# A change to a kernel

A Trainium2 kernel in raw Bass. Each change is traced through the code before it is run; then its result is given, and at the end why.

## The inputs

The reference program's inputs, by name, type and shape:

~~~text
L0_attn_x: float32 [1, 2048, 128]
L0_attn_Wq: float32 [128, 128]
L0_attn_Wk: float32 [128, 128]
L0_attn_Wv: float32 [128, 256]
L0_attn_Wg: float32 [128, 256]
L0_attn_Wgk1: float32 [128, 16]
L0_attn_Wgk2: float32 [16, 128]
L0_attn_bgk2: float32 [128]
L0_attn_Wo: float32 [256, 128]
L0_attn_g_norm_weight: float32 [64]
L0_ffn_Wr: float32 [128, 8]
L0_ffn_br: float32 [8]
L0_ffn_W1: float32 [8, 128, 512]
L0_ffn_b1: float32 [8, 512]
L0_ffn_W2: float32 [8, 512, 128]
L0_ffn_b2: float32 [8, 128]
~~~

## The kernel

This version passes the check below. Parts that the changes do not touch are left out, as marked.

~~~python
from contextlib import ExitStack
import concourse.bass as bass
from concourse import mybir
F32 = mybir.dt.float32
I32 = mybir.dt.int32
U32 = mybir.dt.uint32
ACT = mybir.ActivationFunctionType
ALU = mybir.AluOpType
AX_X = mybir.AxisListType.X
P = 128
HEADS = 4
EPS = 1e-5
GATE_NORMALIZER = 16.0
GROUP = 512
SAFE = 80.0
TOP = 2
AHEAD = 6
def build(nc, x, Wq, Wk, Wv, Wg, Wgk1, Wgk2, bgk2, Wo, g_norm, Wr, br, W1, b1, W2, b2, out):
    _, N, D = x.shape
    R = Wgk1.shape[1]
    DV = Wv.shape[1]
    E = Wr.shape[1]
    H = W1.shape[2]
    dk = P // HEADS
    dv = DV // HEADS
    T = N // P
    NG = N // GROUP
    TG = GROUP // P
    MID = P // 2 - 1
    HC = H // P
    DVC = DV // P
    NB = T // 2
    CAP = N + P
    ROW = D + 2
# ... lines 35 to 38 left out
    rows = nc.dram_tensor("expert_rows", [E * CAP, ROW], F32, kind="Internal").ap()
    results = nc.dram_tensor("expert_results", [TOP * N, D], F32, kind="Internal").ap()
    with ExitStack() as ctx:
        def sb(name, shape, dt=F32):
            return ctx.enter_context(nc.sbuf_tensor(name, shape, dt))
        def sem(name):
            return ctx.enter_context(nc.semaphore(name))
        x_sb = sb("x_sb", [P, T, D])
        wq_sb = sb("wq_sb", [P, P])
        wk_sb = sb("wk_sb", [P, P])
        wv_sb = sb("wv_sb", [P, DV])
        wg_sb = sb("wg_sb", [P, DV])
# ... lines 51 to 55 left out
        wr_sb = sb("wr_sb", [P, E])
        br_sb = sb("br_sb", [P, E])
# ... lines 58 to 60 left out
        b2_sb = sb("b2_sb", [P, E, D])
        ident = sb("ident", [P, P])
        causal = sb("causal", [P, P])
# ... lines 64 to 70 stand in the diff
        expert_row = sb("expert_row", [P, E])
# ... lines 72 to 74 left out
        xT = sb("xT", [P, N])
        wgk1T = sb("wgk1T", [R, P])
        wgk = sb("wgk", [P, P])
        wo_sb = sb("wo_sb", [P, DVC, D])
# ... lines 79 to 88 left out
        tile_decay = sb("tile_decay", [P, T])
        qm = sb("qm", [P, N])
        km = sb("km", [P, N])
        soft, zb = qm, km
# ... lines 93 to 109 stand in the diff
        lstd = sb("lstd", [P, 2, 1])
        rstd = sb("rstd", [P, 2, 1])
        x1T = sb("x1T", [P, 2, P])
        xr = sb("xr", [P, T, TOP, ROW])
        score = sb("score", [P, T, E])
# ... lines 115 to 118 left out
        hit = sb("hit", [P, T, E])
        so_far = sb("so_far", [P, T + 1, E])
# ... lines 121 to 123 left out
        place = sb("place", [P, T, E])
        placed = sb("placed", [P, T, TOP, E])
        slot_f = sb("slot_f", [P, T, TOP])
        slot = sb("slot", [P, T, TOP], U32)
        count = sb("count", [1, E])
# ... lines 129 to 139 left out
        xg = sb("xg", [P, AHEAD, ROW])
        w1_buf = [m[:, n * H:(n + 1) * H] for m in (km, qm) for n in range(AHEAD // 2)]
# ... lines 142 to 154 stand in the diff
        worst = sb("worst", [1, 1])
        wide_flag = sb("wide_flag", [1, 1], I32)
# ... lines 157 to 163 stand in the diff
        s_gatew = sem("gate_weights_loaded")
# ... lines 165 to 170 left out
        s_seed = sem("constants_zeroed")
        s_const = sem("constants_made")
        s_dinit = sem("vector_buffers_set")
        s_job = sem("projection_in_psum")
        s_jact = sem("act_emptied_bank")
# ... lines 176 to 193 left out
        s_flag = sem("range_flag_ready")
# ... lines 195 to 221 stand in the diff
        s_topat = sem("top_indices_found")
# ... lines 223 to 225 left out
        s_sofar = sem("running_hits_done")
# ... lines 227 to 230 left out
        s_weight = sem("weights_done")
        s_place0 = sem("places_taken")
        s_placed = sem("places_picked")
        s_slotf = sem("slots_as_float")
        s_slot = sem("slots_done")
        s_xcopy = sem("second_rows_copied")
        s_pad = sem("rows_padded")
        s_scat = sem("rows_scattered")
        s_tab = sem("table_step")
        s_table = sem("table_done")
        s_xg = [sem(f"rows_gathered{u}") for u in range(AHEAD)]
        s_w1 = [sem(f"w1_gathered{u}") for u in range(AHEAD)]
# ... lines 243 to 245 left out
        s_hb = sem("hidden_upper_in_psum")
# ... lines 247 to 253 left out
        s_ysum = [sem(f"results_loaded{g}") for g in range(NG)]
        s_acc0 = sem("first_result_added")
        s_acc = sem("second_result_added")
        s_fst = sem("final_stats")
# ... lines 258 to 263 stand in the diff
        jobs += [("wgk1T", 0, "dve"), ("wgk", 0, "dve")]
        jobs += [("z", g, "dve") for g in range(NG)]
        jobs += [("v", g, "dve") for g in range(NG)]
# ... lines 267 to 275 left out
        def bank_of(kind, g):
            return bank[at[kind, g] % 8]
        n_act = sum(j[2] == "act" for j in jobs)
# ... lines 279 to 281 left out
        def wide(ap, n):
# ... lines 283 to 298 stand in the diff
            for g in range(NG):
                sp.dma_start(x_sb[:, g * TG:(g + 1) * TG, :], x_tok[:, g * TG:(g + 1) * TG, :]).then_inc(s_x[g], 16)
            sp.dma_start(wv_sb[:, :], Wv).then_inc(s_vgw, 16)
# ... lines 302 to 306 left out
            for e in range(E):
                sp.dma_start(rows[e * CAP:(e + 1) * CAP, :].rearrange("(n p) c -> p n c", p=P),
                             pad_row[:, :].unsqueeze(1).to_broadcast([P, CAP // P, ROW])).then_inc(s_pad, 16)
            sp.dma_start(w2_sb[:, :, :].rearrange("p e (j d) -> p e j d", d=D),
# ... lines 311 to 328 stand in the diff
                sp.dma_start(ysum[:, g * TG:(g + 1) * TG, :],
                             results[g * GROUP * TOP:(g + 1) * GROUP * TOP, :].rearrange("(t p k) d -> p t (k d)", p=P, k=TOP)).then_inc(s_ysum[g], 16)
            for g in range(NG):
                sp.wait_ge(s_result, (g + 1) * TG)
                sp.dma_start(out_tok[:, g * TG:(g + 1) * TG, :], result[:, g * TG:(g + 1) * TG, :]).then_inc(s_stored, 16)
            sp.wait_ge(s_stored, 16 * NG)
        @block.gpsimd
        def _(pool):
# ... lines 337 to 350 stand in the diff
                                     base=0, pattern=[[1, P]], channel_multiplier=-1))
            const(pool.affine_select(out=before[:, :], in_=before[:, :], compare_op=ALU.is_ge, fill=0.0,
                                     base=-1, pattern=[[1, P]], channel_multiplier=-1))
            def count_up(ap, pattern, base, channel):
                const(pool.iota(ap, pattern=pattern, base=base, channel_multiplier=channel,
# ... lines 356 to 362 stand in the diff
            count_up(slot_id[:, :], [[1, SLOTS]], 0, 0)
            count_up(xr[:, :, :, ROW - 1], [[TOP * P, T], [1, TOP]], 0, TOP)
            for g in range(NG):
# ... lines 366 to 368 left out
                pool.wait_ge(s_jact, emptied(at["k", g])[1])
                pool.tensor_tensor(km[:, c], kT[:, c], ek[:, g % 2, :], ALU.mult).then_inc(s_km, 1)
# ... lines 371 to 405 stand in the diff
                    pool.wait_ge(s_out[u], (i // 3) * 16)
                pool.tensor_copy(dest[:, u:u + 1], xg[:, i % AHEAD, ROW - 1:ROW]).then_inc(s_dest, 1)
                pool.wait_ge(s_dest, i + 1)
                pool.wait_ge(s_yw, i + 1)
                pool.indirect_dma_start(out=results[:, :], in_=yw[:, u, :], in_offset=None,
                                        bounds_check=TOP * N - 1, oob_is_err=False,
                                        out_offset=bass.IndirectOffsetOnAxis(ap=dest[:, u:u + 1], axis=0)
# ... lines 413 to 418 stand in the diff
            act.dma_start(wgk2_sb[:, :], Wgk2).then_inc(s_gatew, 16)
# ... lines 420 to 455 left out
            for g in range(NG + 1):
# ... lines 457 to 460 left out
                if g < NG:
# ... lines 462 to 468 stand in the diff
            with act.If(too_wide):
                act.wait_ge(s_kc, NG)
                act.wait_ge(s_qc, NG)
# ... lines 472 to 487 stand in the diff
                act.activation(lstd[:, b, :], mv[:, b, 1:2], ACT.Ln, bias=eps_sb[:, :]).then_inc(s_lstd, 1)
                act.wait_ge(s_lstd, t + 1)
                if t >= 2:
                    act.wait_ge(s_x1, t - 1)
# ... lines 492 to 530 stand in the diff
                if not peeled or i >= 3:
                    act.wait_ge(s_hb, i - 2)
                act.activation(xgT[:, u, :], bank[7][:, 0:P], ACT.Copy).then_inc(s_gT, 1)
            def hidden_lower(i, u, peeled):
# ... lines 535 to 538 left out
                for j in range(HC // 2):
                    act.activation(hT[:, u, j, :], bank[2 * u][:, j * P:(j + 1) * P], ACT.Relu,
                                   bias=b1_sb[:, bass.ds(e * HC + j, 1)]).then_inc(s_hTa, 1)
# ... lines 542 to 547 left out
            for g in range(NG):
                t = slice(g * TG, (g + 1) * TG)
                act.wait_ge(s_fmv, (g + 1) * TG)
# ... lines 551 to 556 stand in the diff
            dve.memset(ones[:, :], 1.0).then_inc(s_dinit, 1)
# ... lines 558 to 564 stand in the diff
            for g in range(NG):
                dve.wait_ge(s_job, at["xT", g] + 1)
                dve.tensor_copy(xT[:, g * GROUP:(g + 1) * GROUP], bank_of("xT", g)).then_inc(s_jdve, 1)
# ... lines 568 to 580 left out
            def log_decays(g):
# ... lines 582 to 585 left out
                dve.wait_ge(s_jdve, emptied(at["z", g])[1])
# ... lines 587 to 593 stand in the diff
                if g >= 2:
                    dve.wait_ge(s_eq, 2 * (g - 1))
                dve.tensor_tensor(tiles(dist[:, g % 2, :]), cg, wide(cg[:, :, MID], P), ALU.subtract).then_inc(s_dist0, 1)
# ... lines 597 to 631 left out
            with dve.If(too_wide):
# ... lines 633 to 652 left out
                dve.memset(qm[:, :], 1.0 / dk).then_inc(s_turn, 1)
                dve.memset(km[:, :], 1.0).then_inc(s_turn, 1)
# ... lines 655 to 663 stand in the diff
                dve.bn_stats(stats[:, b, :], res[:, b, :]).then_inc(s_st, 1)
                dve.wait_ge(s_st, t + 1)
# ... lines 666 to 707 stand in the diff
                for t in (2 * b, 2 * b + 1):
                    dve.max(top8[:, t, :], score[:, t, :]).then_inc(s_top, 1)
# ... lines 710 to 726 left out
            def weigh(b):
                tt = slice(2 * b, 2 * b + 2)
                dve.wait_ge(s_egap, b + 1)
                dve.tensor_scalar(wsum[:, tt], egap[:, tt], 1.0, None, ALU.add).then_inc(s_wsum, 1)
                dve.wait_ge(s_wsum, b + 1)
# ... lines 732 to 740 stand in the diff
                dve.wait_ge(s_place0, b + 1)
                for k in range(TOP):
                    dve.tensor_tensor(placed[:, tt, k, :], hot[:, tt, k, :], place[:, tt, :], ALU.mult).then_inc(s_placed, 1)
                dve.wait_ge(s_placed, TOP * (b + 1))
                dve.tensor_reduce(slot_f[:, tt, :], placed[:, tt, :, :], AX_X, ALU.add).then_inc(s_slotf, 1)
# ... lines 746 to 784 stand in the diff
                ins.then_inc(s_tab, 1)
                dve.wait_ge(s_tab, step[0])
# ... lines 787 to 824 left out
            for i in range(SLOTS):
                if i + 1 < SLOTS:
                    es[i + 1] = hidden_upper(i + 1, (i + 1) % 3, True)
# ... lines 828 to 835 stand in the diff
                for n in range(g * TG, (g + 1) * TG):
                    dve.bn_stats(fstats[:, n, :], acc[:, n, :]).then_inc(s_fst, 1)
# ... lines 838 to 848 stand in the diff
            def job(kind, g):
                i = at[kind, g]
# ... lines 851 to 866 left out
                elif kind == "span":
                    pe.wait_ge(s_widest, 1)
                    last = nc.tensor.transpose(b[0:1, 0:P], widest[:, :], ident[:, :])
                elif kind == "wgk":
                    pe.wait_ge(*emptied(at["wgk1T", 0]))
                    last = mm(b[:, 0:P], wgk1T[:, :], wgk2_sb[:, :], start=True, stop=True)
                elif kind == "z":
                    pe.wait_ge(*emptied(at["xT", g]))
                    pe.wait_ge(*emptied(at["wgk", 0]))
                    last = mm(b[:, :], wgk[:, :], xT[:, c], start=True, stop=True)
                elif kind in ("q", "k"):
# ... lines 878 to 890 stand in the diff
            pe.wait_ge(s_jact, n_act)
# ... lines 892 to 894 left out
            with pe.If(too_wide):
                with pe.Fori(0, dv) as v:
                    turn = v * V_STEPS + 1
                    pe.wait_ge(s_turn, turn + 1)
                    for t in range(T):
                        last = mm(bank[t // TG][:, (t % TG) * P:(t % TG + 1) * P],
                                  v_col[:, t, :, :].rearrange("p h k -> p (h k)"), ident[:, :], start=True, stop=True)
# ... lines 902 to 908 stand in the diff
            def scores(t):
                g = t // TG
# ... lines 911 to 915 left out
                if t:
                    pe.wait_ge(s_aT, t)
                for h in range(HEADS):
# ... lines 919 to 1014 stand in the diff
                pe.wait_ge(s_xg[i % AHEAD], (i // AHEAD + 1) * 16)
# ... lines 1016 to 1071 left out
~~~

## The check

Each version is built for the chip and then run in the instruction-level simulator with its race detector on. The run must end, and the outputs must be finite and agree with the reference within bounds. A version can fail by a data race, a semaphore race, a deadlock, NaN or inf, wrong values, a read of memory that it has not written, or a refusal by the build. The simulator fills memory that was never written with NaN and refuses most reads of bytes that still belong to an earlier tile. The race detector takes semaphore waits and drains, with what follows from them, as order. Queue order serves between TensorE's matmuls and transposes, except in the row-tile case below; on another engine it does not order a compute instruction's write after an earlier compute instruction's read, whatever the distance. It also counts as data races, when nothing orders them, two engines on one PSUM bank and 32-partition quadrant, reads included; two matmuls from different row tiles of one tiling mode into one bank and quadrant; and two Pool instructions in which different Q7 cores both read or both write the same 16 partitions, the cores being counted from each operand's start partition. A wait on an engine's compute instruction covers its earlier compute instructions. Most reads of SBUF or PSUM bytes last written under another tensor's name are refused, padding included.

## Change 1, to the kernel above

~~~diff
--- before.py
+++ after.py
@@ -64,7 +64,8 @@
         keep = sb("keep", [P, P], I32)
         before = sb("before", [P, P])
         ones = sb("ones", [P, P])
-        head_mask = sb("head_mask", [P, HEADS, dv])
+        head_pick = sb("head_pick", [P, HEADS])
+        block_ones = sb("block_ones", [P, P])
         seg = sb("seg", [P, GROUP])
         eps_sb = sb("eps_sb", [P, 1])
         expert_id = sb("expert_id", [P, E])
@@ -93,17 +94,15 @@
         qc = sb("qc", [P, N])
         kc = sb("kc", [P, N])
         v_sb = sb("v_sb", [P, T, DV])
-        gate = sb("gate", [P, T, DV])
+        gate = sb("gate", [P, DVC, N])
         aT = sb("aT", [P, 2, HEADS, P])
         kcT = sb("kcT", [P, 2, P])
         state = sb("state", [P, 2, DV])
-        state_bd = sb("state_bd", [P, 2, HEADS, dv])
-        sq = sb("sq", [P, 2, DV])
-        ms = sb("ms", [P, 2, HEADS])
-        lrms = sb("lrms", [P, 2, HEADS])
-        rrms = sb("rrms", [P, 2, HEADS])
-        og = sb("og", [P, 2, DV])
-        oT = sb("oT", [P, 2, DVC, P])
+        sq = sb("sq", [P, 2, DVC, P])
+        lrms = sb("lrms", [P, DVC, P])
+        rrms = sb("rrms", [P, 2, DVC, P])
+        rgate = sb("rgate", [P, 2, DVC, P])
+        ogT = sb("ogT", [P, 2, DVC, P])
         res = sb("res", [P, 2, D])
         stats = sb("stats", [P, 2, 6])
         mv = sb("mv", [P, 2, 2])
@@ -142,13 +141,14 @@
         xgT, yb, yw = (kT[:, 3 * D * n:3 * D * (n + 1)].rearrange("p (u d) -> p u d", d=D) for n in range(3))
         hT = gT[:, 0:3 * H].rearrange("p (u j t) -> p u j t", j=HC, t=P)
         dest = sb("dest", [P, 3], U32)
-        ysum = gate[:, :, :]
+        ysum = gate[:, :, :].rearrange("p c n -> p (c n)").rearrange("p (t d) -> p t d", d=TOP * D)
         assert DV == TOP * D
         acc = xT[:, :].rearrange("p (t d) -> p t d", d=D)
         fstats = sb("fstats", [P, T, 6])
         fmv = sb("fmv", [P, T, 2])
         flog = sb("flog", [P, T])
         frstd = sb("frstd", [P, T])
+        fshift = sb("fshift", [P, T])
         result = x_sb
         span = sb("span", [P, 2, T])
         widest = sb("widest", [P, 1])
@@ -157,7 +157,6 @@
         decay, outer, states, q_states = qm, km, kc, kc
         v_col = xr[:, :, 0, 0:D].rearrange("p t (h k) -> p t h k", k=dk)
         v_heads = v_sb[:, :, :].rearrange("p t (h v) -> p t h v", v=dv)
-        head_pick = head_mask[:, :, 0]
         psum = ctx.enter_context(nc.psum_tensor("psum", [P, 8, 512], F32))
         bank = [psum[:, i, :] for i in range(8)]
         s_x = [sem(f"x_loaded{g}") for g in range(NG)]
@@ -195,27 +194,22 @@
         s_turn = sem("general_path_turn")
         s_a = sem("scores_in_psum")
         s_aT = sem("scores_masked")
-        s_kt = sem("kc_transposed")
+        s_act_bank = sem("act_bank_written")
+        s_dve_bank = sem("dve_bank_written")
         s_kcT = sem("kc_copied")
-        s_kv = sem("state_update_in_psum")
         s_state = sem("state_updated")
-        s_bd = sem("state_expanded")
         s_o = sem("o_in_psum")
         s_sq = sem("o_squared")
-        s_ms = sem("square_sum_done")
         s_lrms = sem("log_rms_done")
         s_rr = sem("rrms_done")
+        s_rg = sem("gate_over_rms_done")
         s_og = sem("o_gated")
-        s_ot = sem("o_transposed")
-        s_oT = sem("oT_copied")
-        s_y = sem("shared_bank_written")
         s_res = sem("residual_done")
         s_st = sem("stats_done")
         s_mv = sem("mean_var_done")
         s_lstd = sem("log_std_done")
         s_rstd = sem("rstd_done")
         s_x1 = sem("x1_done")
-        s_xt = sem("x1_transposed")
         s_x1T = sem("x1T_copied")
         s_score = sem("score_kept")
         s_top = sem("top8_found")
@@ -258,6 +252,7 @@
         s_fmv = sem("final_mean_var")
         s_flog = sem("final_log")
         s_frs = sem("final_rstd")
+        s_fshift = sem("final_shift")
         s_result = sem("result_done")
         s_stored = sem("stored")
         jobs = [("xT", g, "dve") for g in range(NG)]
@@ -283,16 +278,13 @@
             return ap.unsqueeze(2).to_broadcast([ap.shape[0], ap.shape[1], n])
         V_STEPS = 5 + 2 * NG
         V_END = 1 + dv * V_STEPS
-        AGE_RES, AGE_X1T, AGE_ROUTE, AGE_SCORE = 4, 5, 6, 7
-        ROUNDS = T + AGE_SCORE + 2
+        AGE_O, AGE_GATE, AGE_OUT, AGE_X1T, AGE_ROUTE, AGE_PLACE = 1, 2, 3, 4, 5, 6
+        ROUNDS = T + AGE_PLACE
+        def at_age(i, age):
+            return i - age if 0 <= i - age < T else None
         def batch_at(i, lag):
             t = i - lag
             return t // 2 if 0 <= t < T and t % 2 else None
-        def shared_write(i):
-            return (0 <= i - 3 < T or 0 <= i - AGE_ROUTE < T or batch_at(i, AGE_SCORE + 1) is not None
-                    or i == ROUNDS - 1)
-        def shared_upto(i):
-            return sum(shared_write(n) for n in range(i + 1))
         block = ctx.enter_context(nc.Block())
         @block.sync
         def _(sp):
@@ -311,18 +303,19 @@
                          W2.rearrange("e (j p) d -> p e j d", p=P)).then_inc(s_w2, 16)
             sp.dma_start(b2_sb[:, :, :], b2.partition_broadcast(P)).then_inc(s_w2, 16)
             sp.wait_ge(s_table, 1)
-            sp.wait_ge(s_scat, 16 * T * TOP)
             for i in range(SLOTS):
                 u = i % AHEAD
                 e = sp.value_load(table[0:1, 0, i:i + 1], min_val=0, max_val=E - 1)
                 r = sp.value_load(table[0:1, 1, i:i + 1], min_val=0, max_val=E * CAP - P)
                 if i >= AHEAD:
+                    sp.wait_ge(s_hb, i - AHEAD + 1)
+                sp.dma_start(w1_buf[u], W1[bass.ds(e, 1), :, :].rearrange("a p h -> p (a h)")).then_inc(s_w1[u], 16)
+                if i == 0:
+                    sp.wait_ge(s_scat, 16 * T * TOP)
+                if i >= AHEAD:
                     sp.wait_ge(s_yw, i - AHEAD + 1)
                     sp.wait_ge(s_dest, i - AHEAD + 1)
                 sp.dma_start(xg[:, u, :], rows[bass.ds(r, P), :]).then_inc(s_xg[u], 16)
-                if i >= AHEAD:
-                    sp.wait_ge(s_hb, i - AHEAD + 1)
-                sp.dma_start(w1_buf[u], W1[bass.ds(e, 1), :, :].rearrange("a p h -> p (a h)")).then_inc(s_w1[u], 16)
             for u in range(3):
                 sp.wait_ge(s_out[u], 16 * (SLOTS // 3))
             for g in range(NG):
@@ -337,14 +330,15 @@
             pool.memset(ident[:, :], 0.0).then_inc(s_seed, 1)
             pool.memset(causal[:, :], 1.0).then_inc(s_seed, 1)
             pool.memset(before[:, :], 1.0).then_inc(s_seed, 1)
-            pool.memset(head_mask[:, :, :], 0.0).then_inc(s_seed, 1)
+            pool.memset(head_pick[:, :], 0.0).then_inc(s_seed, 1)
+            pool.memset(block_ones[:, :], 0.0).then_inc(s_seed, 1)
             pool.memset(pad_row[:, :], 0.0).then_inc(s_seed, 1)
             n = [0]
             def const(ins):
                 n[0] += 1
                 ins.then_inc(s_const, 1)
                 pool.wait_ge(s_const, n[0])
-            pool.wait_ge(s_seed, 5)
+            pool.wait_ge(s_seed, 6)
             const(pool.affine_select(out=ident[:, :], in_=ident[:, :], compare_op=ALU.not_equal, fill=1.0,
                                      base=0, pattern=[[-1, P]], channel_multiplier=1))
             const(pool.affine_select(out=causal[:, :], in_=causal[:, :], compare_op=ALU.is_ge, fill=0.0,
@@ -356,7 +350,9 @@
                                 allow_small_or_imprecise_dtypes=True))
             count_up(pad_row[:, ROW - 1:ROW], [[1, 1]], TOP * N, 1)
             for h in range(HEADS):
-                const(pool.memset(head_mask[h * dk:(h + 1) * dk, h, :], 1.0))
+                const(pool.memset(head_pick[h * dk:(h + 1) * dk, h:h + 1], 1.0))
+            for c in range(P // dv):
+                const(pool.memset(block_ones[c * dv:(c + 1) * dv, c * dv:(c + 1) * dv], 1.0))
             count_up(expert_id[:, :], [[1, E]], 0, 0)
             count_up(expert_row[:, :], [[CAP, E]], 0, 0)
             count_up(full_tiles[:, :, :], [[0, E], [P, T]], 0, 0)
@@ -371,35 +367,32 @@
                 pool.wait_ge(s_km, g + 1)
                 pool.wait_ge(s_small, 3 * (g + 1))
                 pool.tensor_tensor(tiles(kc[:, c]), tiles(km[:, c]), wide(er[:, t], P), ALU.mult).then_inc(s_kc, 1)
-            def expand_state(t):
-                pool.wait_ge(s_state, t)
-                if t >= 3:
-                    pool.wait_ge(s_o, t - 2)
-                pool.tensor_tensor(state_bd[:, t % 2, :, :],
-                                   state[:, (t - 1) % 2, :].rearrange("p (h v) -> p h v", v=dv),
-                                   head_mask[:, :, :], ALU.mult).then_inc(s_bd, 1)
-            def copy_row(t):
-                pool.wait_ge(s_x1, t + 1)
-                pool.tensor_copy(xr[:, t, 1, 0:D], xr[:, t, 0, 0:D]).then_inc(s_xcopy, 1)
-            def scatter_rows(b):
-                pool.wait_ge(s_slot, b + 1)
-                pool.wait_ge(s_weight, b + 1)
-                pool.wait_ge(s_xcopy, 2 * (b + 1))
-                if b == 0:
-                    pool.wait_ge(s_pad, 16 * E)
-                for t in (2 * b, 2 * b + 1):
-                    for k in range(TOP):
-                        pool.indirect_dma_start(out=rows[:, :], in_=xr[:, t, k, :], in_offset=None,
-                                                out_offset=bass.IndirectOffsetOnAxis(ap=slot[:, t, k:k + 1], axis=0)
-                                                ).then_inc(s_scat, 16)
+            def gate_over_rms(t):
+                pool.wait_ge(s_rr, t + 1)
+                if t >= 2:
+                    pool.wait_ge(s_og, t - 1)
+                pool.tensor_tensor(rgate[:, t % 2, :, :], rrms[:, t % 2, :, :], gate[:, :, t * P:(t + 1) * P],
+                                   ALU.mult).then_inc(s_rg, 1)
+            def scatter_rows(t):
+                for k in range(TOP):
+                    pool.indirect_dma_start(out=rows[:, :], in_=xr[:, t, k, :], in_offset=None,
+                                            out_offset=bass.IndirectOffsetOnAxis(ap=slot[:, t, k:k + 1], axis=0)
+                                            ).then_inc(s_scat, 16)
+            pool.wait_ge(s_pad, 16 * E)
+            pool.wait_ge(s_jact, n_act)
             for i in range(ROUNDS + 1):
-                if 0 < i < T:
-                    expand_state(i)
-                if 0 <= i - AGE_RES < T:
-                    copy_row(i - AGE_RES)
-                b = batch_at(i, AGE_SCORE + 2)
+                t = at_age(i, AGE_GATE)
+                if t is not None:
+                    gate_over_rms(t)
+                b = batch_at(i, AGE_PLACE)
                 if b is not None:
-                    scatter_rows(b)
+                    pool.wait_ge(s_slot, b + 1)
+                    pool.wait_ge(s_weight, b + 1)
+                    pool.wait_ge(s_xcopy, 2 * (b + 1))
+                    scatter_rows(2 * b)
+                b = batch_at(i, AGE_PLACE + 1)
+                if b is not None:
+                    scatter_rows(2 * b + 1)
             def scatter_results(i, u, peeled):
                 pool.wait_ge(s_xg[i % AHEAD], (i // AHEAD + 1) * 16)
                 if not peeled or i >= 3:
@@ -413,6 +406,10 @@
                                         ).then_inc(s_out[u], 16)
             for i in range(SLOTS):
                 scatter_results(i, i % 3, True)
+            for g in range(NG):
+                t = slice(g * TG, (g + 1) * TG)
+                pool.wait_ge(s_ysum[g], 16)
+                pool.tensor_tensor(acc[:, t, :], ysum[:, t, 0:D], xr[:, t, 0, 0:D], ALU.add).then_inc(s_acc0, 1)
         @block.scalar
         def _(act):
             act.dma_start(wgk1_sb[:, :], Wgk1).then_inc(s_gatew, 16)
@@ -462,7 +459,7 @@
                     take_qk(g)
             for g in range(2 * NG):
                 act.wait_ge(s_job, at["g", g] + 1)
-                act.activation(gate[:, 2 * g:2 * g + 2, :], bank_of("g", g).rearrange("p (t v) -> p t v", v=DV),
+                act.activation(gate[:, g % DVC, g // DVC * GROUP:(g // DVC + 1) * GROUP], bank_of("g", g),
                                ACT.Silu).then_inc(s_jact, 1)
             act.wait_ge(s_flag, 1)
             too_wide = act.value_load(wide_flag[0:1, 0:1], min_val=0, max_val=1)
@@ -472,16 +469,22 @@
                 act.preload_act_table_set("natural_log_exp_and_others")
                 act.activation(decay[:, :], gT[:, :], ACT.Exp, scale=1 / GATE_NORMALIZER).then_inc(s_turn, 1)
             act.preload_act_table_set("natural_log_exp_and_others")
+            def inverse_rms(t):
+                act.activation(lrms[:, :, :], bank[6][:, 256:512].rearrange("p (c t) -> p c t", t=P), ACT.Ln,
+                               bias=eps_sb[:, :], scale=1.0 / dv).then_inc(s_lrms, 1)
+                act.wait_ge(s_lrms, t + 1)
+                if t >= 2:
+                    act.wait_ge(s_rg, t - 1)
+                act.activation(rrms[:, t % 2, :, :], lrms[:, :, :], ACT.Exp, scale=-0.5).then_inc(s_rr, 1)
+            def copy_kcT(t):
+                act.activation(kcT[:, t % 2, :], bank[6][:, 0:P], ACT.Copy).then_inc(s_kcT, 1)
             def copy_x1T(t):
-                act.wait_ge(s_xt, t + 1)
                 if t >= 2:
-                    act.wait_ge(s_y, shared_upto(t - 2 + AGE_ROUTE))
-                act.activation(x1T[:, t % 2, :], bank[7][:, 0:P], ACT.Copy).then_inc(s_x1T, 1)
-            def copy_kcT(t):
-                act.wait_ge(s_kt, t + 1)
-                if t >= 2:
-                    act.wait_ge(s_kv, t - 1)
-                act.activation(kcT[:, t % 2, :], bank[6][:, 0:P], ACT.Copy).then_inc(s_kcT, 1)
+                    act.wait_ge(s_dve_bank, t - 2 + AGE_ROUTE)
+                act.activation(x1T[:, t % 2, :], bank[6][:, P:2 * P], ACT.Copy).then_inc(s_x1T, 1)
+            def copy_row(t):
+                act.wait_ge(s_x1, t + 1)
+                act.activation(xr[:, t, 1, 0:D], xr[:, t, 0, 0:D], ACT.Copy).then_inc(s_xcopy, 1)
             def inverse_std(t):
                 b = t % 2
                 act.wait_ge(s_mv, t + 1)
@@ -492,39 +495,20 @@
                 act.activation(rstd[:, b, :], lstd[:, b, :], ACT.Exp, scale=-0.5).then_inc(s_rstd, 1)
             def square_o(t):
                 act.wait_ge(s_o, t + 1)
-                if t >= 2:
-                    act.wait_ge(s_ms, t - 1)
-                act.activation(sq[:, t % 2, :], bank[4 + t % 2][:, 0:DV], ACT.Square).then_inc(s_sq, 1)
-            def inverse_rms(t):
-                b = t % 2
-                act.wait_ge(s_ms, t + 1)
-                act.activation(lrms[:, b, :], ms[:, b, :], ACT.Ln, bias=eps_sb[:, :], scale=1.0 / dv).then_inc(s_lrms, 1)
-                act.wait_ge(s_lrms, t + 1)
-                if t >= 2:
-                    act.wait_ge(s_og, HEADS * (t - 1))
-                act.activation(rrms[:, b, :], lrms[:, b, :], ACT.Exp, scale=-0.5).then_inc(s_rr, 1)
-            def copy_oT(t):
-                act.wait_ge(s_ot, t + 1)
-                if t >= 2:
-                    act.wait_ge(s_y, shared_upto(t - 2 + 3))
-                act.activation(oT[:, t % 2, :, :], bank[6][:, 0:DV].rearrange("p (c t) -> p c t", t=P),
-                               ACT.Copy).then_inc(s_oT, 1)
+                act.activation(sq[:, t % 2, :, :], bank[4 + t % 2][:, 0:DV].rearrange("p (c t) -> p c t", t=P),
+                               ACT.Square).then_inc(s_sq, 1)
             for i in range(ROUNDS):
-                if 0 <= i - AGE_ROUTE < T:
-                    copy_x1T(i - AGE_ROUTE)
-                if i < T:
-                    copy_kcT(i)
-                if 0 <= i - AGE_RES < T:
-                    inverse_std(i - AGE_RES)
-                if 0 <= i - 1 < T:
-                    square_o(i - 1)
-                    inverse_rms(i - 1)
-                b = batch_at(i, AGE_SCORE)
+                b = batch_at(i, AGE_PLACE)
                 if b is not None:
                     act.wait_ge(s_gap, b + 1)
                     act.activation(egap[:, 2 * b:2 * b + 2], gap[:, 2 * b:2 * b + 2], ACT.Exp).then_inc(s_egap, 1)
-                if 0 <= i - 2 < T:
-                    copy_oT(i - 2)
+                if i <= T - 1 + AGE_X1T:
+                    act.wait_ge(s_act_bank, i + 1)
+                for age, stage in ((AGE_GATE, inverse_rms), (0, copy_kcT), (AGE_X1T, copy_x1T),
+                                   (AGE_OUT, inverse_std), (AGE_X1T, copy_row), (AGE_O, square_o)):
+                    t = at_age(i, age)
+                    if t is not None:
+                        stage(t)
             act.wait_ge(s_table, 1)
             def copy_rows(i, u, peeled):
                 act.wait_ge(s_gt, i + 1)
@@ -551,6 +535,11 @@
                 act.activation(flog[:, t], fmv[:, t, 1], ACT.Ln, bias=eps_sb[:, :]).then_inc(s_flog, 1)
                 act.wait_ge(s_flog, g + 1)
                 act.activation(frstd[:, t], flog[:, t], ACT.Exp, scale=-0.5).then_inc(s_frs, 1)
+                act.wait_ge(s_frs, g + 1)
+                act.wait_ge(s_fshift, g + 1)
+                for n in range(g * TG, (g + 1) * TG):
+                    act.activation(result[:, n, :], acc[:, n, :], ACT.Identity, bias=fshift[:, n:n + 1],
+                                   scale=frstd[:, n:n + 1]).then_inc(s_result, 1)
         @block.vector
         def _(dve):
             dve.memset(seg[:, :], 1.0).then_inc(s_dinit, 1)
@@ -558,7 +547,8 @@
             dve.memset(aT[:, :, :, :], 0.0).then_inc(s_dinit, 1)
             dve.memset(eps_sb[:, :], EPS).then_inc(s_dinit, 1)
             dve.memset(so_far[:, 0, :], 0.0).then_inc(s_dinit, 1)
-            dve.wait_ge(s_dinit, 5)
+            dve.memset(state[:, :, :], 0.0).then_inc(s_dinit, 1)
+            dve.wait_ge(s_dinit, 6)
             dve.memset(seg[:, 0::P], 0.0).then_inc(s_dinit, 1)
             dve.wait_ge(s_const, 2)
             dve.tensor_copy(keep[:, :], causal[:, :]).then_inc(s_dinit, 1)
@@ -587,7 +577,7 @@
                 dve.scalar_tensor_tensor(gT[:, c], zb[:, c], 0.0, soft[:, c], ALU.min, ALU.subtract).then_inc(s_g, 1)
                 dve.wait_ge(s_g, g + 1)
                 if g == 0:
-                    dve.wait_ge(s_dinit, 7)
+                    dve.wait_ge(s_dinit, 8)
                 dve.tensor_tensor_scan(cum[:, c], seg[:, :], gT[:, c], 0.0, ALU.mult, ALU.add).then_inc(s_cum, 1)
                 dve.wait_ge(s_cum, g + 1)
                 dve.tensor_tensor(rest[:, t], cg[:, :, P - 1], cg[:, :, MID], ALU.subtract).then_inc(s_rest, 1)
@@ -655,9 +645,30 @@
                 dve.memset(kc[:, :], 0.0).then_inc(s_turn, 1)
                 dve.tensor_copy(keep[:, :], ident[:, :]).then_inc(s_turn, 1)
                 dve.wait_ge(s_turn, V_END + 4)
+            def mask_scores(t):
+                dve.wait_ge(s_a, t + 1)
+                if t >= 2:
+                    dve.wait_ge(s_o, t - 1)
+                dve.copy_predicated(aT[:, t % 2, :, :], keep[:, :].unsqueeze(1).to_broadcast([P, HEADS, P]),
+                                    psum[:, 0:HEADS, 0:P]).then_inc(s_aT, 1)
             def residual(t):
-                b = t % 2
-                dve.tensor_tensor(res[:, b, :], bank[4 + (t + 1) % 2][:, 0:D], x_sb[:, t, :], ALU.add).then_inc(s_res, 1)
+                dve.tensor_tensor(res[:, t % 2, :], bank[7][:, 256:256 + D], x_sb[:, t, :], ALU.add).then_inc(s_res, 1)
+            def update_state(t):
+                if t >= 2:
+                    dve.wait_ge(s_o, t)
+                if t:
+                    dve.wait_ge(s_state, HEADS * t)
+                for h in range(HEADS):
+                    r = slice(h * dk, (h + 1) * dk)
+                    v = slice(h * dv, (h + 1) * dv)
+                    if t == 0:
+                        ins = dve.tensor_copy(state[r, 0, v], bank[7][r, v])
+                    else:
+                        ins = dve.scalar_tensor_tensor(state[r, t % 2, v], state[r, (t - 1) % 2, v], tile_decay[r, t:t + 1],
+                                                       bank[7][r, v], ALU.mult, ALU.add)
+                    ins.then_inc(s_state, 1)
+            def take_score(t):
+                dve.tensor_tensor(score[:, t, :], bank[7][:, 384:384 + E], br_sb[:, :], ALU.add).then_inc(s_score, 1)
             def mean_var(t):
                 b = t % 2
                 dve.wait_ge(s_res, t + 1)
@@ -666,42 +677,15 @@
                 if t >= 2:
                     dve.wait_ge(s_x1, t - 1)
                 dve.bn_aggr(mv[:, b, :], stats[:, b, :]).then_inc(s_mv, 1)
+            def gate_o(t):
+                dve.wait_ge(s_rg, t + 1)
+                dve.tensor_tensor(ogT[:, t % 2, :, :], bank[4 + t % 2][:, 0:DV].rearrange("p (c t) -> p c t", t=P),
+                                  rgate[:, t % 2, :, :], ALU.mult).then_inc(s_og, 1)
             def normalize(t):
                 b = t % 2
                 dve.wait_ge(s_rstd, t + 1)
                 dve.tensor_scalar(xr[:, t, 0, 0:D], res[:, b, :], mv[:, b, 0:1], rstd[:, b, :],
                                   ALU.subtract, ALU.mult).then_inc(s_x1, 1)
-            def mask_scores(t):
-                dve.wait_ge(s_a, t + 1)
-                if t >= 2:
-                    dve.wait_ge(s_o, t - 1)
-                dve.copy_predicated(aT[:, t % 2, :, :], keep[:, :].unsqueeze(1).to_broadcast([P, HEADS, P]),
-                                    psum[:, 0:HEADS, 0:P]).then_inc(s_aT, 1)
-            def update_state(t):
-                dve.wait_ge(s_kv, t + 1)
-                if t >= 2:
-                    dve.wait_ge(s_bd, t - 1)
-                if t == 0:
-                    dve.tensor_copy(state[:, 0, :], bank[7][:, 0:DV]).then_inc(s_state, 1)
-                else:
-                    dve.wait_ge(s_state, t)
-                    dve.scalar_tensor_tensor(state[:, t % 2, :], state[:, (t - 1) % 2, :], tile_decay[:, t:t + 1],
-                                             bank[7][:, 0:DV], ALU.mult, ALU.add).then_inc(s_state, 1)
-            def square_sum(t):
-                dve.wait_ge(s_sq, t + 1)
-                if t >= 2:
-                    dve.wait_ge(s_lrms, t - 1)
-                dve.tensor_reduce(ms[:, t % 2, :], sq[:, t % 2, :].rearrange("p (h v) -> p h v", v=dv), AX_X, ALU.add).then_inc(s_ms, 1)
-            def gate_o(t):
-                dve.wait_ge(s_rr, t + 1)
-                if t >= 2:
-                    dve.wait_ge(s_ot, t - 1)
-                for h in range(HEADS):
-                    v = slice(h * dv, (h + 1) * dv)
-                    dve.scalar_tensor_tensor(og[:, t % 2, v], bank[4 + t % 2][:, v], rrms[:, t % 2, h:h + 1],
-                                             gate[:, t, v], ALU.mult, ALU.mult).then_inc(s_og, 1)
-            def take_score(t):
-                dve.tensor_tensor(score[:, t, :], bank[4 + (t + AGE_ROUTE) % 2][:, P:P + E], br_sb[:, :], ALU.add).then_inc(s_score, 1)
             def choose(b):
                 tt = slice(2 * b, 2 * b + 2)
                 dve.wait_ge(s_score, 2 * b + 2)
@@ -732,9 +716,9 @@
                 dve.reciprocal(xr[:, tt, 0, D], wsum[:, tt]).then_inc(s_w1st, 1)
                 dve.wait_ge(s_w1st, b + 1)
                 dve.tensor_tensor(xr[:, tt, 1, D], egap[:, tt], xr[:, tt, 0, D], ALU.mult).then_inc(s_weight, 1)
-            def take_places(b, i):
+            def take_places(b):
                 tt = slice(2 * b, 2 * b + 2)
-                dve.tensor_tensor(place[:, tt, :], bank[4 + (i - 1) % 2][:, 256:256 + 2 * E].rearrange("p (t e) -> p t e", e=E),
+                dve.tensor_tensor(place[:, tt, :], bank[7][:, 400:400 + 2 * E].rearrange("p (t e) -> p t e", e=E),
                                   expert_row[:, :].unsqueeze(1).to_broadcast([P, 2, E]), ALU.add).then_inc(s_place0, 1)
             def find_slots(b):
                 tt = slice(2 * b, 2 * b + 2)
@@ -746,39 +730,31 @@
                 dve.wait_ge(s_slotf, b + 1)
                 dve.tensor_copy(slot[:, tt, :], slot_f[:, tt, :]).then_inc(s_slot, 1)
             dve.wait_ge(s_router, 32)
-            dve.wait_ge(s_const, 13)
-            for i in range(ROUNDS + 1):
-                if shared_write(i - 1):
-                    dve.wait_ge(s_y, shared_upto(i - 1))
-                    if 0 <= i - AGE_RES < T:
-                        residual(i - AGE_RES)
-                    if 0 <= i - AGE_SCORE < T:
-                        take_score(i - AGE_SCORE)
-                    b = batch_at(i, AGE_SCORE + 2)
-                    if b is not None:
-                        take_places(b, i)
-                    if i == ROUNDS:
-                        dve.tensor_copy(count[:, :], bank[4 + (i - 1) % 2][0:1, 320:320 + E]).then_inc(s_tab, 1)
-                if 0 <= i - AGE_RES < T:
-                    mean_var(i - AGE_RES)
+            dve.wait_ge(s_const, 15)
+            for i in range(ROUNDS):
                 if i < T:
                     mask_scores(i)
-                if 0 <= i - 1 < T:
-                    update_state(i - 1)
-                    square_sum(i - 1)
-                b = batch_at(i, AGE_SCORE)
+                if i:
+                    dve.wait_ge(s_dve_bank, i)
+                for age, stage in ((AGE_OUT, residual), (AGE_O, update_state), (AGE_ROUTE, take_score)):
+                    t = at_age(i, age)
+                    if t is not None:
+                        stage(t)
+                placing = batch_at(i, AGE_PLACE)
+                if placing is not None:
+                    take_places(placing)
+                if i == ROUNDS - 1:
+                    dve.tensor_copy(count[:, :], bank[7][0:1, 432:432 + E]).then_inc(s_tab, 1)
+                if placing is not None:
+                    weigh(placing)
+                    find_slots(placing)
+                for age, stage in ((AGE_OUT, mean_var), (AGE_GATE, gate_o), (AGE_OUT, normalize)):
+                    t = at_age(i, age)
+                    if t is not None:
+                        stage(t)
+                b = batch_at(i, AGE_ROUTE)
                 if b is not None:
                     choose(b)
-                if 0 <= i - AGE_RES < T:
-                    normalize(i - AGE_RES)
-                if 0 <= i - 1 < T:
-                    gate_o(i - 1)
-                b = batch_at(i, AGE_SCORE + 1)
-                if b is not None:
-                    weigh(b)
-                b = batch_at(i, AGE_SCORE + 2)
-                if b is not None:
-                    find_slots(b)
             step = [1]
             def chain(ins):
                 step[0] += 1
@@ -828,8 +804,6 @@
                 weighted(i, i % 3, es.pop(i), True)
             for g in range(NG):
                 t = slice(g * TG, (g + 1) * TG)
-                dve.wait_ge(s_ysum[g], 16)
-                dve.tensor_tensor(acc[:, t, :], ysum[:, t, 0:D], xr[:, t, 0, 0:D], ALU.add).then_inc(s_acc0, 1)
                 dve.wait_ge(s_acc0, g + 1)
                 dve.tensor_tensor(acc[:, t, :], acc[:, t, :], ysum[:, t, D:2 * D], ALU.add).then_inc(s_acc, 1)
                 dve.wait_ge(s_acc, g + 1)
@@ -838,11 +812,9 @@
                 for n in range(g * TG, (g + 1) * TG):
                     dve.wait_ge(s_fst, n + 1)
                     dve.bn_aggr(fmv[:, n, :], fstats[:, n, :]).then_inc(s_fmv, 1)
-            for g in range(NG):
+                dve.wait_ge(s_fmv, (g + 1) * TG)
                 dve.wait_ge(s_frs, g + 1)
-                for n in range(g * TG, (g + 1) * TG):
-                    dve.tensor_scalar(result[:, n, :], acc[:, n, :], fmv[:, n, 0:1], frstd[:, n:n + 1],
-                                      ALU.subtract, ALU.mult).then_inc(s_result, 1)
+                dve.scalar_tensor_tensor(fshift[:, t], fmv[:, t, 0], -1.0, frstd[:, t], ALU.mult, ALU.mult).then_inc(s_fshift, 1)
         @block.tensor
         def _(pe):
             mm = nc.tensor.matmul
@@ -878,13 +850,15 @@
                     if g == 0:
                         pe.wait_ge(s_projw, 32)
                     last = mm(b[:, :], (wq_sb if kind == "q" else wk_sb)[:, :], xT[:, c], start=True, stop=True)
-                else:
+                elif kind == "v":
                     if g == 0:
                         pe.wait_ge(s_vgw, 32)
-                    w = wv_sb if kind == "v" else wg_sb
                     for u in range(2):
                         t = 2 * g + u
-                        last = mm(b[:, u * DV:(u + 1) * DV], xT[:, t * P:(t + 1) * P], w[:, :], start=True, stop=True)
+                        last = mm(b[:, u * DV:(u + 1) * DV], xT[:, t * P:(t + 1) * P], wv_sb[:, :], start=True, stop=True)
+                else:
+                    m, n = g % DVC, g // DVC
+                    last = mm(b[:, :], wg_sb[:, m * P:(m + 1) * P], xT[:, n * GROUP:(n + 1) * GROUP], start=True, stop=True)
                 last.then_inc(s_job, 1)
             for kind, g, _ in jobs:
                 job(kind, g)
@@ -902,7 +876,7 @@
                     last.then_inc(s_turn, 1)
                     pe.wait_ge(s_turn, turn + 3 + 2 * NG)
                     for t in range(T):
-                        last = mm(bank[4][:, t * HEADS:(t + 1) * HEADS], q_states[:, t * P:(t + 1) * P], head_pick,
+                        last = mm(bank[4][:, t * HEADS:(t + 1) * HEADS], q_states[:, t * P:(t + 1) * P], head_pick[:, :],
                                   start=True, stop=True)
                     last.then_inc(s_turn, 1)
                 pe.wait_ge(s_turn, V_END + 4)
@@ -919,96 +893,85 @@
                     r = slice(h * dk, (h + 1) * dk)
                     last = mm(bank[h][:, 0:P], km[r, c], qm[r, c], start=True, stop=True)
                 last.then_inc(s_a, 1)
+            def act_bank_read(i):
+                for s, age in ((s_kcT, 0), (s_lrms, AGE_GATE), (s_x1T, AGE_X1T)):
+                    t = at_age(i, age)
+                    if t is not None:
+                        pe.wait_ge(s, t + 1)
+            def dve_bank_read(i):
+                for s, age, steps in ((s_state, AGE_O, HEADS), (s_res, AGE_OUT, 1), (s_score, AGE_ROUTE, 1)):
+                    t = at_age(i, age)
+                    if t is not None:
+                        pe.wait_ge(s, steps * (t + 1))
+                b = batch_at(i, AGE_PLACE)
+                if b is not None:
+                    pe.wait_ge(s_place0, b + 1)
             def transpose_kc(t):
+                return nc.tensor.transpose(bank[6][:, 0:P], kc[:, t * P:(t + 1) * P], ident[:, :])
+            def sum_squares(t):
+                pe.wait_ge(s_sq, t + 1)
+                return mm(bank[6][:, 256:512], block_ones[:, :], sq[:, t % 2, :, :].rearrange("p c t -> p (c t)"),
+                          start=True, stop=True)
+            def transpose_x1(t):
+                pe.wait_ge(s_x1, t + 1)
+                return nc.tensor.transpose(bank[6][:, P:2 * P], xr[:, t, 0, 0:D], ident[:, :])
+            def update(t):
+                return mm(bank[7][:, 0:DV], kcT[:, t % 2, :], v_sb[:, t, :], start=True, stop=True)
+            def project_out(t):
+                pe.wait_ge(s_og, t + 1)
+                for c in range(DVC):
+                    last = mm(bank[7][:, 256:256 + D], ogT[:, t % 2, c, :], wo_sb[:, c, :], start=(c == 0), stop=(c == DVC - 1))
+                return last
+            def route(t):
+                return mm(bank[7][:, 384:384 + E], x1T[:, t % 2, :], wr_sb[:, :], start=True, stop=True)
+            def rank(b):
+                pe.wait_ge(s_sofar, 2 * b + 2)
+                mm(bank[7][:, 400:400 + 2 * E], before[:, :], hit[:, 2 * b:2 * b + 2, :].rearrange("p t e -> p (t e)"),
+                   start=True, stop=False)
+                return mm(bank[7][:, 400:400 + 2 * E], ones[:, :], so_far[:, 2 * b:2 * b + 2, :].rearrange("p t e -> p (t e)"),
+                          start=False, stop=True)
+            def attend(t):
+                b = bank[4 + t % 2]
+                pe.wait_ge(s_aT, t + 1)
+                if t >= 2:
+                    pe.wait_ge(s_og, t - 1)
                 if t:
-                    pe.wait_ge(s_kcT, t)
-                if t >= 3:
-                    pe.wait_ge(s_oT, t - 2)
-                nc.tensor.transpose(bank[6][:, 0:P], kc[:, t * P:(t + 1) * P], ident[:, :]).then_inc(s_kt, 1)
-            def update(t, i):
-                pe.wait_ge(s_kcT, t + 1)
-                if 0 <= i - 1 - AGE_X1T < T:
-                    pe.wait_ge(s_x1T, i - AGE_X1T)
-                if t:
-                    pe.wait_ge(s_state, t)
-                mm(bank[7][:, 0:DV], kcT[:, t % 2, :], v_sb[:, t, :], start=True, stop=True).then_inc(s_kv, 1)
-            def shared_read(i):
-                if 0 <= i - 3 < T:
-                    pe.wait_ge(s_res, i - 3 + 1)
-                if 0 <= i - AGE_ROUTE < T:
-                    pe.wait_ge(s_score, i - AGE_ROUTE + 1)
-                n = batch_at(i, AGE_SCORE + 1)
-                if n is not None:
-                    pe.wait_ge(s_place0, n + 1)
-            def attend(t, i):
-                b = bank[4 + t % 2]
-                if t >= 2:
-                    pe.wait_ge(s_og, HEADS * (t - 1))
-                shared_read(i - 1)
-                if t:
-                    pe.wait_ge(s_bd, t)
-                    mm(b[:, 0:DV], qc[:, t * P:(t + 1) * P], state_bd[:, t % 2, :, :].rearrange("p h v -> p (h v)"),
-                       start=True, stop=True, skip_group_check=True)
-                pe.wait_ge(s_aT, t + 1)
+                    pe.wait_ge(s_state, HEADS * t)
+                    for c in range(DVC):
+                        mm(b[:, c * P:(c + 1) * P], state[:, (t - 1) % 2, c * P:(c + 1) * P], qc[:, t * P:(t + 1) * P],
+                           start=(c == 0), stop=True, skip_group_check=True)
                 for h in range(HEADS):
-                    last = mm(b[:, h * dv:(h + 1) * dv], aT[:, t % 2, h, :], v_sb[:, t, h * dv:(h + 1) * dv],
-                              start=(t == 0 and h == 0), stop=True, skip_group_check=True)
+                    c, r = h // DVC, (h % DVC) * dv
+                    last = mm(b[r:r + dv, c * P:(c + 1) * P], v_sb[:, t, h * dv:(h + 1) * dv], aT[:, t % 2, h, :],
+                              start=(t == 0 and c == 0), stop=True, skip_group_check=True)
                 last.then_inc(s_o, 1)
-            def transpose_o(t):
-                pe.wait_ge(s_og, HEADS * (t + 1))
-                pe.wait_ge(s_kcT, min(t + 3, T))
-                if t + 2 >= T:
-                    pe.wait_ge(s_oT, t)
-                for c in range(DVC):
-                    last = nc.tensor.transpose(bank[6][:, c * P:(c + 1) * P], og[:, t % 2, c * P:(c + 1) * P], ident[:, :])
-                last.then_inc(s_ot, 1)
-            def project_out(t, b):
-                pe.wait_ge(s_oT, t + 1)
-                for c in range(DVC):
-                    last = mm(b[:, 0:D], oT[:, t % 2, c, :], wo_sb[:, c, :], start=(c == 0), stop=(c == DVC - 1))
-                return last
-            def route(t, b):
-                pe.wait_ge(s_x1T, t + 1)
-                return mm(b[:, P:P + E], x1T[:, t % 2, :], wr_sb[:, :], start=True, stop=True)
-            def rank(n, b):
-                pe.wait_ge(s_sofar, 2 * n + 2)
-                mm(b[:, 256:256 + 2 * E], before[:, :], hit[:, 2 * n:2 * n + 2, :].rearrange("p t e -> p (t e)"),
-                   start=True, stop=False)
-                return mm(b[:, 256:256 + 2 * E], ones[:, :], so_far[:, 2 * n:2 * n + 2, :].rearrange("p t e -> p (t e)"),
-                          start=False, stop=True)
-            def transpose_x1(t, i):
-                pe.wait_ge(s_x1, t + 1)
-                if i - 1 < T:
-                    pe.wait_ge(s_state, i)
-                if t:
-                    pe.wait_ge(s_x1T, t)
-                nc.tensor.transpose(bank[7][:, 0:P], xr[:, t, 0, 0:D], ident[:, :]).then_inc(s_xt, 1)
             pe.wait_ge(s_wo2, 1)
             pe.wait_ge(s_router, 32)
             for i in range(ROUNDS):
                 if i < T:
                     scores(i)
-                    transpose_kc(i)
-                if 0 <= i - 1 < T:
-                    update(i - 1, i)
-                    attend(i - 1, i)
-                if 0 <= i - 2 < T:
-                    transpose_o(i - 2)
-                if shared_write(i):
-                    b = bank[4 + i % 2]
-                    shared_read(i - 2)
-                    if 0 <= i - 3 < T:
-                        last = project_out(i - 3, b)
-                    if 0 <= i - AGE_ROUTE < T:
-                        last = route(i - AGE_ROUTE, b)
-                    n = batch_at(i, AGE_SCORE + 1)
-                    if n is not None:
-                        last = rank(n, b)
+                if i <= T - 1 + AGE_X1T:
+                    if i:
+                        act_bank_read(i - 1)
+                    for age, stage in ((0, transpose_kc), (AGE_GATE, sum_squares), (AGE_X1T, transpose_x1)):
+                        t = at_age(i, age)
+                        if t is not None:
+                            last = stage(t)
+                    last.then_inc(s_act_bank, 1)
+                if i:
+                    dve_bank_read(i - 1)
+                    for age, stage in ((AGE_O, update), (AGE_OUT, project_out), (AGE_ROUTE, route)):
+                        t = at_age(i, age)
+                        if t is not None:
+                            last = stage(t)
+                    b = batch_at(i, AGE_PLACE)
+                    if b is not None:
+                        last = rank(b)
                     if i == ROUNDS - 1:
-                        last = mm(b[:, 320:320 + E], ones[:, :], so_far[:, T, :], start=True, stop=True)
-                    last.then_inc(s_y, 1)
-                if 0 <= i - AGE_X1T < T:
-                    transpose_x1(i - AGE_X1T, i)
+                        last = mm(bank[7][:, 432:432 + E], ones[:, :], so_far[:, T, :], start=True, stop=True)
+                    last.then_inc(s_dve_bank, 1)
+                if at_age(i, AGE_O) is not None:
+                    attend(i - AGE_O)
             pe.wait_ge(s_table, 1)
             pe.wait_ge(s_w2, 32)
             def transpose_rows(i, u, peeled):
~~~

### Trace

1. The diff, in order:
 - Tensors: `head_mask` becomes `head_pick` and `block_ones`; `gate` becomes [P, DVC, N]; `state_bd`, `ms`, `og`, `oT` go; `rgate`, `ogT`, `fshift` come; `ysum` is a view of `gate`.
 - Semaphores: `s_kt`, `s_kv`, `s_bd`, `s_ms`, `s_ot`, `s_oT`, `s_y`, `s_xt` go; `s_act_bank`, `s_dve_bank`, `s_rg`, `s_fshift` come.
 - Ages become O 1, GATE 2, OUT 3, X1T 4, ROUTE 5, PLACE 6, with ROUNDS = T + 6.
 - SP: W1 loads move ahead of the scatter wait.
 - Pool: new constants, gate over rms, per-tile scatters, first final add.
 - ACT: bank 6 stages, row copy, final result.
 - DVE: bank 7 stages, per-head state, gating.
 - PE: transposed g projection, two round-based banks, transposed attend.

2. Constants. Seeds are `ident`, `causal`, `before`, `head_pick`, `block_ones`, `pad_row`: six, matching `wait_ge(s_seed, 6)`. The const calls are 3 selects, `pad_row` 1, heads 4, block_ones P//dv = 2 (taking dv = 64), then five count-ups: 15, matching `wait_ge(s_const, 15)`. The added `state` memset gives `s_dinit` 6, then seg 7 and keep 8; the scan waits for 8. All counts agree.

3. The g projection. For g = 0, 1, 2, `m, n = g % DVC, g // DVC` gives (0,0), (1,0), (0,1). ACT stores into `gate[:, g % DVC, g // DVC * GROUP:...]`, the same place. `s_vgw` is now waited only in the v branch; the g jobs' position in the list is left out, but v jobs follow z directly. Nothing printed is wrong here.

4. Attend and PSUM bits. For t = 0, heads 0 and 1 start in rows 0–63 and 64–127, clearing the whole bank in their quadrants. Heads 2 and 3 write columns 128:256 with clear bits, so they overwrite. For t > 0 the c = 0 state matmul clears all four quadrants, c = 1 overwrites, and the heads then add. This is the clear-by-bank-and-quadrant rule of the Trainium skill's PSUM page. K is 128 throughout, so no second row tile is involved. Off-diagonal `state` blocks are zero from the memset, and `state[r, ..., v]` fills only the diagonal ones. The result is [v, token], as `block_ones`, `gate` and `ogT` expect.

5. State reuse. `update_state(t)` writes slot t % 2, last read by attend(t−1); `wait_ge(s_o, t)` covers that, and `wait_ge(s_state, HEADS * t)` covers the preceding DVE reads. The instruction has one PSUM input and equal start quadrants. Legal.

6. Does PE rewrite bank 6 or 7 while it is being read? `act_bank_read(i - 1)` waits for `s_kcT`, `s_lrms` and `s_x1T`; `dve_bank_read(i - 1)` waits for `s_state` in HEADS steps, `s_res`, `s_score` and `s_place0`. Each bank has one reading engine, which begins after `s_act_bank` i+1 or `s_dve_bank` i. Columns 0:256, 256:384, 384, 400 and 432 are disjoint for E up to 16. The banks are guarded.

7. Single-buffer `lrms`: is Ln(t) ordered after Exp(t−1)? ACT round t+2 waits for `s_act_bank`, and PE's `sum_squares(t)` waited for `s_sq` t+1. That increment comes from the last ACT instruction of round t+1, later than Exp(t−1). Ordered. For `sq[t % 2]`, ACT round t+1 waits for `s_act_bank` t+2, which is past `sum_squares(t-2)` in PE round t. Ordered too.

8. `res[t % 2]` in `residual(t)`, DVE round t+3, has no own wait. DVE waits for `s_dve_bank` t+3, and PE in that round passed `transpose_x1(t-1)` with `wait_ge(s_x1, t)`. That covers normalize(t−2). `ogT` is safe likewise: `s_dve_bank` t+2 is past `project_out(t-2)`.

9. Now the operands PE reads that ACT writes. The old `update` had `wait_ge(s_kcT, t + 1)` and the old `route` had `wait_ge(s_x1T, t + 1)`; both are gone. The replacement is `act_bank_read(i - 1)`, which sits under `if i <= T - 1 + AGE_X1T:`, that is i ≤ T+3.
 - `update(t)` runs in round t+1, at most T. `act_bank_read(t)` waits for `s_kcT` t+1. Covered.
 - `route(t)` runs in round t+5. For t = 0, round 5 calls `act_bank_read(4)`, whose age-4 tile is 0, so `s_x1T` ≥ 1. Covered.
 - For t = T−2, round T+3 calls `act_bank_read(T+2)`, waiting for `s_x1T` ≥ T−1. Covered.
 - For t = T−1, round T+4 fails the condition. `act_bank_read(T+3)`, the only call that would wait for `s_x1T` ≥ T, never runs.

10. Could another wait close it for T−1? `transpose_x1(T-1)` goes out in PE round T+3 and raises `s_act_bank` to T+4. ACT round T+3 then runs `copy_x1T(T-1)`, writing `x1T[:, (T-1) % 2, :]`. PE continues with its bank 7 work of round T+3, `route(T-2)` and the `rank` of the batch, then enters round T+4. There `dve_bank_read(T+3)` evaluates: age 1 gives T+2, none; age 3 gives T, none; age 5 gives T−2, so `s_score` ≥ T−1; age 6 gives T−3, odd since T = 4·NG, so `s_place0` for that batch. Both increments come from DVE round T+3, in `take_score(T-2)` and `take_places`.

11. Do those DVE instructions follow the ACT copy? In DVE round T+3 they wait for `s_dve_bank` T+3, raised by PE's round T+3 bank 7 matmul, which waited for nothing from that ACT copy. The `s_egap` wait in `weigh` comes after `take_places`, and the matching ACT exp precedes `copy_x1T(T-1)` anyway. DVE round T+2's `normalize(T-1)` waited for an ACT `rstd` of round T+2, also earlier. `attend` does not run at T+4, and the next place PE's bank 7 work reaches is `route(T-1)` with

 `mm(bank[7][:, 384:384 + E], x1T[:, t % 2, :], wr_sb[:, :], ...)`.

 Nothing makes PE wait for the write of that x1T slot. The slot holds tile T−3 until the copy lands. The engines run independently except through semaphores, as the Trainium skill's architecture overview states, so this is an unordered write and read of SBUF.

12. Remaining places. Scatters wait for `s_slot`, `s_weight` and `s_xcopy`. The final loop goes DVE `s_fmv`, ACT `s_frs`, DVE `s_fshift`, ACT result: no cycle. Within the rounds every wait points to an earlier round or an earlier stage of the same one; for example `sum_squares(i-2)` needs ACT's round i−1. No hang appears.

13. Weighing. One fault stands: the last tile's router matmul reads `x1T` with no order against ACT's copy. It needs no special input, since the missing wait is fixed by the loop bounds. In time the copy would probably land first, because the DVE round trip is longer, so values may well be right; but a detector that accepts only waits and drains, with what follows from them, as order between two engines should report the pair. Forecast: a data race on `x1T` in round T+4.

Verdict before the run: it fails with a data race (chance of passing: 5 in 100).

### Result

The version failed with a data race.

~~~text
RaceCondition: Single-core race (core 0)
READ(x1T) without proper synchronization with prior op WRITE(x1T) which is Activation instruction #190, but this READ is only synchronized with Activation instructions through #187.
Prior Instruction I-2234 : ACT Activation wait:S[dve_bank_written]>=18 out=[dt.float32@x1T_set+128:[[256, 128], [1, 128]]] in=[dt.float32@psum_set+3200:[[4096, 128], [1, 128]], 0, 1, 0] func=ActivationFunctionType.Copy  update:S[x1T_copied]++1
Current Instruction I-6458 :  PE Matmult wait:S[places_taken]>=7 out=[dt.float32@psum_set+3968:[[4096, 128], [1, 8]]] in=[dt.float32@wr_sb_set:[[8, 128], [1, 8]], dt.float32@x1T_set+128:[[256, 128], [1, 128]]] start_tensor_calc=True stop_tensor_calc=True tile_size=(128, 128) tile_position=(0, 0)  update:S[dve_bank_written]++1
~~~

## Trying a fix

Step 9 found it. T is 16, so `S[dve_bank_written]>=18` marks `copy_x1T(15)`, and `S[places_taken]>=7` marks PE round 20, where `route(15)` reads slot 1, `x1T_set+128`. A repair can put `s_x1T` before that read; `route` covers every tile without depending on the bank guard.

~~~diff
--- before.py
+++ after.py
@@ -924,4 +924,5 @@
                 return last
             def route(t):
+                pe.wait_ge(s_x1T, t + 1)
                 return mm(bank[7][:, 384:384 + E], x1T[:, t % 2, :], wr_sb[:, :], start=True, stop=True)
             def rank(b):
~~~

The wait orders each router matmul after the ACT copy it reads. It cannot close a cycle: `copy_x1T(15)` needs `s_act_bank` 19 and `s_dve_bank` 18, both raised before PE round 20. No count changes, and `s_x1T` reaches 16. The remaining risk is a second fault in the two last rounds, the table or the reworked final loop, which the stop may have hidden. Their printed waits look complete, so passing is likely. Chance of passing: 86 in 100.

The patched version passed the check.

The run confirms that waiting on `s_x1T` in `route` clears the report and that no second fault shows; on a chip it was not run. The patch cures the fault. For tiles before the last the wait repeats what `act_bank_read` gives, so it adds no order there. The forecast's "`copy_x1T(15)` needs `s_act_bank` 19" is off: ACT round 19 waits for 20. PE round 19 raises it, so the conclusion stands.

## Why change 1 failed

The deciding rule is that engines synchronize only through semaphores, as the Trainium skill's architecture overview states. Before the change, the wait that `route` itself made on `s_x1T` protected the read for every tile, whatever the round. A chip is exposed as well: a late copy would route the last tile from tile 13's `x1T`. Whether timing ever lets that happen was not run.

The trace in hindsight. Step 9 decided it, by evaluating the `act_bank_read` guard at round T+4, and its finding that `update` stays covered holds. Steps 10 and 11 ruled out the other routes. The ACT `rstd` of round T+2 that step 11 names agrees with the message: counting back from #190 over `egap` and `copy_row(14)`, #187 is the second activation of `inverse_std(15)`. Step 1 overstates one item: the scatter wait stands under `if i == 0:` after the first W1 load, so only that load moves ahead of it. Step 2's dv = 64 follows from `DV == TOP * D` with D = 128. Step 3 left the g jobs' position open because those lines are left out; the patched version passes with that part unchanged, which settles it for the simulator. Step 13's remark that the copy would probably land first was not tested.

To carry over. When per-consumer waits are folded into a guard called once per pipeline round, evaluate the guard's last call against the last consumer: where the guard stops with the producer's last round, as here, a consumer one stage older than that producer still runs one round later.
